# A change to a kernel

A Trainium2 kernel in raw Bass. Each change is traced through the code before it is run; then its result is given, and at the end why.

## The kernel

This version passes the check below. Parts that the changes do not touch are left out, as marked.

~~~python
from contextlib import ExitStack
import concourse.bass as bass
from concourse import mybir
F32 = mybir.dt.float32
BF16 = mybir.dt.bfloat16
FP16 = mybir.dt.float16
U32 = mybir.dt.uint32
ALU = mybir.AluOpType
ACT = mybir.ActivationFunctionType
AX = mybir.AxisListType
P = 128
RING = 4
X_RING = 3
EPS = 1e-5
def preact_involution_kernel(nc, x, dw, a1, gam1, bet1, mu1, var1, pw, a2, gam2, bet2, mu2, var2, W, b, out):
    B, C, H, WD = x.shape
    KK = 9
    NPIX = H * WD
    TILES = B * C // P
    ROWS = 7
    CH = ROWS * WD
    CHUNKS = H // ROWS
    QUARTERS = CHUNKS // 2
    QP = 2 * CH
    QR = 2 * ROWS
    HP, WP = H + 2, WD + 2
    UNITS = QUARTERS * KK
    SLOTS = 3
    JOBS = CHUNKS // 2
    N_GROUP = 2 * NPIX
# ... lines 31 to 37 stand in the diff
        def sb(name, shape, dt):
            return ctx.enter_context(nc.sbuf_tensor(name, shape, dt))
        def sem(name):
            return ctx.enter_context(nc.semaphore(name))
        xb = sb("xb", [P, X_RING, NPIX], F32)
        signs = sb("signs", [P, 2, HP, WP], BF16)
# ... lines 44 to 50 stand in the diff
        ident = sb("ident", [P, P], FP16)
        ident_bf = sb("ident_bf", [P, P], BF16)
        pw_k = sb("pw_k", [P, P], BF16)
        dw_diag = sb("dw_diag", [P, KK, P], BF16)
        pw_block = sb("pw_block", [P, P], BF16)
        pw_a = sb("pw_a", [P, P], BF16)
        pw_b = sb("pw_b", [P, P], BF16)
        ident_sg = sb("ident_sg", [P, P], BF16)
        pw_a_sg = sb("pw_a_sg", [P, P], BF16)
        pw_b_sg = sb("pw_b_sg", [P, P], BF16)
        ident_f32 = sb("ident_f32", [P, P], F32)
        w_t = sb("w_t", [P, KK, C], F32)
        bias = sb("bias", [P, KK], F32)
        col = sb("col", [P, 30], F32)
        minus_half = sb("minus_half", [P, 2], F32)
        minus_k_terms = sb("minus_k_terms", [P, 1], BF16)
        dws = sb("dws", [P, KK], F32)
        RAW = KK * C + C + 2 * KK + 10
        raw = prod[:, 0, 0, 0:RAW]
        LARGE = KK * C + KK
        w_raw, b_raw = raw[:, 0:KK * C], raw[:, KK * C:LARGE]
# ... lines 72 to 78 stand in the diff
         SG, NTAU, A_SC, B_SC, A_BI, B_BI,
         HALF_T0, NEG_HALF_T0, KEEP_A, KEEP_B, STEP_A, STEP_B, W_A, W_B,
         TMP, VE1, VE2,
         SGD, NEG_D, S2_SG, NEG_K, NEG_DK, Z_BI) = range(30)
        SUM0, SH0, NM0, SQ0, SHV0, VAR0, RP0, R0, ZS, ZB, INVZ, RATIO, NEG_ZS, HALF_B = range(14)
        SUM1, SH1, NM1, SQ1, SHV1, VARIANCE1, RP1, QS, QB, B4, INV1, QS_ZS, MEAN1, CEN1 = range(14, 28)
        sums = sb("sums", [P, 2, JOBS], F32)
        scaled = sb("scaled", [P, JOBS], F32)
        def c_(n):
            return col[:, n:n + 1]
        def two(n):
# ... lines 90 to 100 stand in the diff
        sum0_done, nm0_done, sq0_done, var0_done, r0_done = sem("sum0_done"), sem("nm0_done"), sem("sq0_done"), sem("var0_done"), sem("r0_done")
        signs_done, inv_z_done, ratio_done = sem("signs_done"), sem("inv_z_done"), sem("ratio_done")
        sum1_done, nm1_done, sq1_done, var1_done, r1_done = sem("sum1_done"), sem("nm1_done"), sem("sq1_done"), sem("var1_done"), sem("r1_done")
        shuffled = [sem(f"shuffled_{name}") for name in ("mean0", "var0", "mean1", "var1")]
        pow0_done, pow1_done, r0_step, r1_step = sem("pow0_done"), sem("pow1_done"), sem("r0_step"), sem("r1_step")
        last_summed = sem("last_summed")
        q_done, inverse_done, b4_done = sem("q_done"), sem("inverse_done"), sem("b4_done")
        mirrored = [sem("mirrored0"), sem("mirrored1")]
        dw_ready, ab_done, pw_ready, relu_done, h_ready, x1_done = (
            sem("dw_ready"), sem("ab_done"), sem("pw_ready"), sem("relu_done"), sem("h_ready"), sem("x1_done"))
        taps_ready, prod_done = sem("taps_ready"), sem("prod_done")
        summed67, summed45, summed36, summed = sem("summed67"), sem("summed45"), sem("summed36"), sem("summed")
        folded, paired = [sem(f"folded{i}") for i in range(BUFS)], sem("paired")
        mean_added, summed67_first = sem("mean_added"), sem("summed67_first")
        stored = [sem("stored0"), sem("stored1")]
        def wait(eng, s, value):
            if value > 0:
                eng.wait_ge(s, value)
        class Tile:
            def __init__(self, n):
                self.n, self.slot, self.x_slot, self.par = n, n % RING, n % X_RING, n % 2
                self.first, self.last = n == 0, n == TILES - 1
            def count(self, per, plus=0):
# ... lines 124 to 165 stand in the diff
                else:
                    sp.wait_ge(summed, quarter(t, qq) + 1)
                sp.dma_start(out_t[t.n, :, qq * QP:(qq + 1) * QP],
                             ob[:, qq % 2, :]).then_inc(stored[qq % 2], 16)
            def mirror_half(t, half):
                wait(sp, q_done, t.count(2, half + 1))
                for side in range(2):
                    own, other = slice(side * C, side * C + C), slice(P - C - side * C, P - side * C)
# ... lines 174 to 193 stand in the diff
        def _(pool):
# ... lines 195 to 201 stand in the diff
                               pattern=[[-1, P]], channel_multiplier=1).then_inc(ident_ready, 1)
            pool.wait_ge(var_eps_ready, 1)
            pool.tensor_tensor(col[:, RS1:RS2 + 1], col[:, VE1:VE2 + 1], minus_half[:], ALU.pow).then_inc(rs_ready, 1)
            pool.wait_ge(consts_ready, 1)
            def s_(t, n):
                return st[:, t.slot, n:n + 1]
            def rstd(t, shuf, own, other, var, var_done, power, pow_done):
                wait(pool, shuf, t.count(1, 1))
                pool.tensor_scalar(s_(t, var), s_(t, own), s_(t, other), EPS * N_GROUP, ALU.add, ALU.add).then_inc(var_done, 1)
                wait(pool, var_done, t.count(1, 1))
                pool.tensor_tensor(s_(t, power), s_(t, var), minus_half[:, 0:1], ALU.pow).then_inc(pow_done, 1)
            def rstd0(t):
                rstd(t, shuffled[1], SQ0, SHV0, VAR0, var0_done, RP0, pow0_done)
            def rstd1(t):
                rstd(t, shuffled[3], SQ1, SHV1, VARIANCE1, var1_done, RP1, pow1_done)
# ... lines 217 to 242 left out
            def add36(t, qq):
# ... lines 244 to 246 left out
                pool.tensor_tensor(pr[3], pr[3], pr[6], ALU.add).then_inc(summed36, 1)
            def final(t, qq):
                g = quarter(t, qq)
                pr = planes(g)
                wait(pool, stored[qq % 2], t.count(16 * 2, 16 * (qq // 2)))
# ... lines 252 to 293 stand in the diff
                for out_side in range(2):
                    for side in range(2):
# ... lines 296 to 308 stand in the diff
                        own = slice(image * C, image * C + C)
# ... lines 310 to 404 stand in the diff
                acts(s_(t, ZB), s_(t, NM0), ACT.Identity, scale=s_(t, R0), bias=c_(Z_BI))
                acts(s_(t, NEG_ZS), s_(t, ZS), ACT.Copy, scale=-1.0 / N_GROUP).then_inc(r0_done, 1)
                act.wait_ge(r0_done, t.count(1, 1))
                acts(s_(t, HALF_B), s_(t, ZB), ACT.Copy, scale=-0.5 / JOBS)
            def q_pass(t):
                if t.first:
                    act.wait_ge(bias_ready, 1)
                act.wait_ge(pow1_done, t.count(1, 1))
                acts(s_(t, QS), s_(t, RP1), ACT.Copy, scale=float(N_GROUP) ** 0.5).then_inc(r1_step, 1)
                acts(s_(t, MEAN1), s_(t, NM1), ACT.Copy, scale=-1.0)
                act.wait_ge(r1_step, t.count(1, 1))
                acts(s_(t, QS_ZS), s_(t, QS), ACT.Copy, scale=s_(t, ZS))
                acts(s_(t, QB), s_(t, CEN1), ACT.Copy, scale=s_(t, QS)).then_inc(r1_done, 1)
                act.wait_ge(r1_done, t.count(1, 1))
                wait(act, prod_done, t.count(UNITS, -UNITS))
            def q_half(t, half):
                a, z = half * H // 2, (half + 1) * H // 2
                acts(q[:, t.par, 1 + a:1 + z, 1:1 + WD], rows3(xb[:, t.x_slot, :])[:, a:z, :], ACT.Identity,
                     scale=s_(t, QS_ZS), bias=s_(t, QB)).then_inc(q_done, 1)
            def centre_bias(t):
                act.wait_ge(inverse_done, t.count(1, 1))
                acts(s_(t, B4), s_(t, INV1), ACT.Identity, bias=bias[:, 4:5]).then_inc(b4_done, 1)
            def add_mean(t, qq):
                g = quarter(t, qq)
# ... lines 429 to 463 stand in the diff
            steps = [0]
            def then(ins):
                steps[0] += 1
                ins.then_inc(dve_set, 1)
                dve.wait_ge(dve_set, steps[0])
            def s_(t, n):
                return st[:, t.slot, n:n + 1]
            PAIR = [i ^ 1 for i in range(32)]
            def shuffle(t, ready, own, other, shuf):
                wait(dve, ready, t.count(1, 1))
                v.stream_shuffle(s_(t, other), s_(t, own), PAIR).then_inc(shuf, 1)
            def mean0(t):
                shuffle(t, sum0_done, SUM0, SH0, shuffled[0])
            def var0(t):
                shuffle(t, sq0_done, SQ0, SHV0, shuffled[1])
            def mean1(t):
# ... lines 480 to 488 stand in the diff
            then(v.tensor_scalar(c_(SGD), p_(A2), 1.0, -2.0, ALU.is_gt, ALU.mult))
            then(v.tensor_scalar(c_(SGD), c_(SGD), 1.0, None, ALU.add))
            v.tensor_scalar(ident_sg[:], ident[:], c_(SGD), None, ALU.mult).then_inc(signs_ready, 1)
            v.tensor_copy(ident_bf[:], ident[:]).then_inc(signs_ready, 1)
# ... lines 493 to 495 left out
            dve.wait_ge(rs_ready, 1)
            for g, be, mu, rs, s, t in ((GAM1, BET1, MU1, RS1, S1, T1), (GAM2, BET2, MU2, RS2, S2, T2)):
                then(v.tensor_tensor(c_(s), p_(g), c_(rs), ALU.mult))
# ... lines 499 to 505 stand in the diff
            then(v.tensor_scalar(c_(NTAU), c_(NTAU), 1.0, None, ALU.add))
            then(v.tensor_tensor(two(A_SC), two(S1), two(SG), ALU.mult))
            then(v.tensor_scalar(two(A_BI), two(SG), c_(T1), None, ALU.mult))
            then(v.tensor_scalar(c_(HALF_T0), c_(T1), 0.0, 0.5, ALU.is_equal, ALU.mult))
            v.tensor_scalar(c_(NEG_HALF_T0), c_(HALF_T0), -1.0, None, ALU.mult)
            v.tensor_scalar(two(KEEP_A), two(A_BI), 0.0, None, ALU.is_le)
            v.tensor_scalar(c_(TMP), c_(HALF_T0), -1.0, 1.0, ALU.mult, ALU.add)
            then(v.tensor_scalar(two(STEP_A), two(A_SC), 0.0, c_(HALF_T0), ALU.not_equal, ALU.mult))
# ... lines 514 to 520 stand in the diff
            then(v.tensor_tensor(c_(NEG_K), c_(NEG_K), c_(STEP_A), ALU.add))
            then(v.tensor_tensor(minus_k_terms[:], c_(NEG_K), c_(STEP_B), ALU.add))
            then(v.tensor_scalar(c_(NEG_D), p_(A2), -1.0, None, ALU.add))
# ... lines 524 to 549 stand in the diff
            def ratio(t):
                dve.wait_ge(inv_z_done, t.count(1, 1))
                v.tensor_scalar(s_(t, RATIO), s_(t, INVZ), c_(S2_SG), None, ALU.mult).then_inc(ratio_done, 1)
            def x1_sum(t, j):
                if j == 0:
# ... lines 555 to 561 stand in the diff
                v.reciprocal(s_(t, INV1), s_(t, QS)).then_inc(inverse_done, 1)
            def product(t, u):
                qq, k = divmod(u, KK)
                dy, dx = divmod(k, 3)
                if u == 0:
                    dve.wait_ge(q_done, t.count(2, 2))
                if u == 4:
                    dve.wait_ge(b4_done, t.count(1, 1))
                g = quarter(t, qq)
                if k == 0:
                    wait(dve, folded[g % BUFS], 16 * (g // BUFS))
                if k == 3:
# ... lines 574 to 580 stand in the diff
                    psum.rearrange("p j (a b) -> p j a b", b=WD),
                    s_(t, B4) if k == 4 else bias[:, k:k + 1],
                    q[:, t.par, r:r + QR, dx:dx + WD].rearrange("p (j a) b -> p j a b", j=2),
                    ALU.add, ALU.mult).then_inc(prod_done, 1)
            def pair(t, qq):
                g = quarter(t, qq)
                if on_pool(g):
# ... lines 588 to 594 stand in the diff
                pr = prod[:, g % BUFS, :, :]
                dve.wait_ge(prod_done, KK * (g + 1))
                v.tensor_tensor(pr[:, 0:3, :], pr[:, 0:3, :], pr[:, 3:6, :], ALU.add).then_inc(last_summed, 1)
                dve.wait_ge(last_summed, 1)
                dve.wait_ge(mean_added, g // 2 + 1)
                v.tensor_tensor(pr[:, 0:3, :], pr[:, 0:3, :], pr[:, 6:9, :], ALU.add).then_inc(last_summed, 1)
                dve.wait_ge(last_summed, 2)
                v.tensor_tensor(pr[:, 0, :], pr[:, 0, :], pr[:, 1, :], ALU.add).then_inc(last_summed, 1)
# ... lines 603 to 649 stand in the diff
MEAN_DELAY = 11
ADD45_DELAY = 18
ADD36_DELAY = 20
OUT_DELAY = 22
# ... lines 654 to 672 left out
~~~

## The check

Each version is built for the chip and then run in the instruction-level simulator with its race detector on. The run must end, and the outputs must be finite and agree with the reference within bounds. A version can fail by a data race, a semaphore race, a deadlock, NaN or inf, wrong values, a read of memory that it has not written, or a refusal by the build. The simulator fills memory that was never written with NaN and refuses most reads of bytes that still belong to an earlier tile.

## Change 1, to the kernel above

~~~diff
--- before.py
+++ after.py
@@ -31,7 +31,7 @@
     BUFS = 3
     PLANES = 9
     PAIR_K = KK - 1
-    assert P == 2 * C and UNITS % SLOTS == 0 and CH <= 512
+    assert P == 2 * C and CH <= 512
     x_t = x.rearrange("(n s) c h w -> n (s c) (h w)", s=2)
     out_t = out.rearrange("(n s) c h w -> n (s c) (h w)", s=2)
     with ExitStack() as ctx:
@@ -44,7 +44,7 @@
         q = sb("q", [P, 2, HP, WP], F32)
         mirror = sb("mirror", [P, 2, QUARTERS, ROWS, WP], F32)
         unused = sb("unused", [P, NPIX], BF16)
-        ab = sb("ab", [P, 2, 2, CH], BF16)
+        ab = sb("ab", [P, 2, 2, 2, CH], BF16)
         prod = sb("prod", [P, BUFS, PLANES, QP], F32)
         ob = sb("ob", [P, 2, QP], F32)
         st = sb("st", [P, RING, 28], F32)
@@ -72,7 +72,7 @@
         pw_raw, dw_raw = raw[:, LARGE:LARGE + C], raw[:, LARGE + C:LARGE + C + KK]
         prm = raw[:, RAW - 10:RAW]
         tap_ps = ctx.enter_context(nc.psum_tensor("tap_ps", [P, SLOTS, 2, 512], F32))
-        conv_ps = ctx.enter_context(nc.psum_tensor("conv_ps", [P, 2, 512], F32))
+        dw_ps = ctx.enter_context(nc.psum_tensor("dw_ps", [P, 2, 512], F32))
         A1, GAM1, BET1, MU1, VAR1, A2, GAM2, BET2, MU2, VAR2 = range(10)
         (RS1, RS2,
          S1, SA, T1, S2, T2,
@@ -90,11 +90,10 @@
             return col[:, n:n + 2]
         def p_(n):
             return prm[:, n:n + 1]
-        params_in, bn2_in, weights_in = sem("params_in"), sem("bn2_in"), sem("weights_in")
-        w_in, w_both_in = sem("w_in"), sem("w_both_in")
+        signed_in, bn1_in, bn2_in, w_in = sem("signed_in"), sem("bn1_in"), sem("bn2_in"), sem("w_in")
         ident_ready, pads_ready, half_ready = sem("ident_ready"), sem("pads_ready"), sem("half_ready")
         pool_set, dve_set, act_set = sem("pool_set"), sem("dve_set"), sem("act_set")
-        var_eps_ready, rs_ready, signs_ready = sem("var_eps_ready"), sem("rs_ready"), sem("signs_ready")
+        var_eps_ready, rs_ready, signs_ready, signs_set = sem("var_eps_ready"), sem("rs_ready"), sem("signs_ready"), sem("signs_set")
         bias_ready, w_turned, pw_turned, k_ready, pwk_ready = sem("bias_ready"), sem("w_turned"), sem("pw_turned"), sem("k_ready"), sem("pwk_ready")
         consts_ready, w_copied = sem("consts_ready"), sem("w_copied")
         x_loaded = [sem(f"x_loaded{i}") for i in range(X_RING)]
@@ -124,42 +123,60 @@
                 return self.n * per + plus
             def rounds(self, per=16):
                 return (self.n // X_RING + 1) * per
-        def program(step):
-            for i in range(-3, TILES + 1):
-                step(*(Tile(i + d) if 0 <= i + d < TILES else None for d in range(-1, 4)))
+        def tiles(place, g, delay=0):
+            for n in range(TILES):
+                if UNITS * n + EARLY.get(n, {}).get(place, COURSE[place]) + delay == g:
+                    yield Tile(n)
+        def jobs(g, delay):
+            for j in range(JOBS):
+                for t in tiles(f"job{j}", g, delay):
+                    yield t, j
+        def quarters(g, delay):
+            qq, rest = divmod(g - delay, KK)
+            if not rest and 0 <= qq < TILES * QUARTERS:
+                yield Tile(qq // QUARTERS), qq % QUARTERS
+        def taps(g):
+            if 0 <= g < TILES * UNITS:
+                yield Tile(g // UNITS), g % UNITS
+        units = range(-2 * UNITS - 4, TILES * UNITS + 2 * UNITS)
         def quarter(t, qq):
             return t.n * QUARTERS + qq
         def on_pool(g):
             return g % 2 == 1
         def planes(g):
             return [prod[:, g % BUFS, n, :] for n in range(PLANES)]
-        def due(u, delay, first, every, count, now, later):
-            for piece in range(count):
-                at = first + every * piece + delay
-                tile = now if at < UNITS else later
-                if tile and at % UNITS == u:
-                    yield tile, piece
-        def jobs_due(u, delay, mid, front):
-            return due(u, delay, FIRST_JOB, JOB_EVERY, JOBS, front, mid)
-        def quarters_due(u, delay, done, taps):
-            return due(u, delay, 0, KK, QUARTERS, taps, done)
+        def slots_in_turn():
+            freed, holder, found = {}, [None] * SLOTS, {}
+            for g in units:
+                for t, j in jobs(g, X1_DELAY):
+                    freed["job", t.count(JOBS, j)] = len(freed)
+                for t, u in taps(g):
+                    if u % KK != PAIR_K or on_pool(g // KK):
+                        freed["tap", g] = len(freed)
+                for t, qq in quarters(g, KK):
+                    if not on_pool(quarter(t, qq)):
+                        freed["tap", KK * quarter(t, qq) + PAIR_K] = len(freed)
+            for g in units:
+                uses = [("tap", g) for _ in taps(g)] + [("job", t.count(JOBS, j)) for t, j in jobs(g, PW_DELAY)]
+                for use in uses:
+                    slot = min(range(SLOTS), key=lambda s: freed.get(holder[s], -1))
+                    found[use] = slot, holder[slot]
+                    holder[slot] = use
+            return found
+        slots = slots_in_turn()
         def rows3(ap):
             return ap.rearrange("p (a b) -> p a b", b=WD)
         block = ctx.enter_context(nc.Block())
         @block.sync
         def _(sp):
-            for n, v in enumerate((a1, gam1, bet1, mu1, var1)):
-                sp.dma_start(prm[0:C, n:n + 1], v.rearrange("(c a) -> c a", a=1)).then_inc(params_in, 16)
-            sp.dma_start(pw_raw[0:C, :], pw).then_inc(params_in, 16)
-            sp.dma_start(dw_raw[0:C, :], dw.rearrange("c a i j -> c (a i j)")).then_inc(params_in, 16)
+            sp.dma_start(dw_raw, dw.rearrange("c a i j -> c (a i j)").unsqueeze(0).broadcast_to([2, C, KK])).then_inc(signed_in, 16)
+            sp.dma_start(pw_raw, pw.unsqueeze(0).broadcast_to([2, C, C])).then_inc(signed_in, 16)
             sp.dma_start(xb[:, 0, :], x_t[0]).then_inc(x_loaded[0], 16)
-            sp.dma_start(w_raw[0:C, :].rearrange("c (k i) -> c k i", k=KK), W.rearrange("(c k) i -> c k i", k=KK)).then_inc(w_in, 16)
-            sp.dma_start(b_raw[0:C, :], b.rearrange("(c k) -> c k", k=KK)).then_inc(w_in, 16)
-            sp.wait_ge(params_in, 16 * 7)
-            sp.wait_ge(bn2_in, 16 * 5)
-            sp.dma_start(raw[C:P, LARGE:RAW], raw[0:C, LARGE:RAW]).then_inc(weights_in, 16)
-            sp.wait_ge(w_in, 16 * 2)
-            sp.dma_start(raw[C:P, 0:LARGE], raw[0:C, 0:LARGE]).then_inc(w_both_in, 16)
+            sp.dma_start(w_raw.rearrange("p (k i) -> p k i", k=KK),
+                         W.rearrange("(c k) i -> c k i", k=KK).unsqueeze(0).broadcast_to([2, C, KK, C])).then_inc(w_in, 16)
+            sp.dma_start(b_raw, b.rearrange("(c k) -> c k", k=KK).unsqueeze(0).broadcast_to([2, C, KK])).then_inc(w_in, 16)
+            for n in range(1, X_RING):
+                sp.dma_start(xb[:, n, :], x_t[n]).then_inc(x_loaded[n], 16)
             def store(t, qq):
                 if t.last and qq == QUARTERS - 1:
                     sp.wait_ge(last_summed, 4)
@@ -174,20 +191,20 @@
                     for qq in range(half * 2, half * 2 + 2):
                         first = (2 * qq + side) * ROWS + 1
                         sp.dma_start(mirror[own, t.par, qq, :, :], q[other, t.par, first:first + ROWS, :]).then_inc(mirrored[half], 16)
-            def step(done, taps, mid, front, load):
-                if load and not load.first:
-                    wait(sp, q_done, load.count(2, -4))
-                    sp.dma_start(xb[:, load.x_slot, :],
-                                 x_t[load.n]).then_inc(x_loaded[load.x_slot], 16)
-                for u in range(UNITS):
-                    for t, qq in quarters_due(u, OUT_DELAY + 1, done, taps):
-                        store(t, qq)
-                    for half in range(2):
-                        if mid and u == Q_AT[half] + 1:
-                            if half == 0:
-                                wait(sp, taps_ready, mid.count(UNITS, -UNITS))
-                            mirror_half(mid, half)
-            program(step)
+            def load(t):
+                sp.wait_ge(q_done, t.count(2, 2 - 2 * X_RING))
+                sp.dma_start(xb[:, t.x_slot, :], x_t[t.n]).then_inc(x_loaded[t.x_slot], 16)
+            for g in units:
+                for t, qq in quarters(g, OUT_DELAY + 1):
+                    store(t, qq)
+                for half in range(2):
+                    for t in tiles(f"q{half}", g, 1):
+                        if half == 0:
+                            wait(sp, taps_ready, t.count(UNITS, -UNITS))
+                        mirror_half(t, half)
+                for t in tiles("load", g):
+                    if t.n >= X_RING:
+                        load(t)
             for s in stored:
                 sp.wait_ge(s, 16 * 2 * TILES)
         @block.gpsimd
@@ -195,7 +212,7 @@
             pool.memset(minus_half[:], -0.5).then_inc(pool_set, 1)
             pool.memset(ident[:], 0.0).then_inc(pool_set, 1)
             for n, v in enumerate((a2, gam2, bet2, mu2, var2)):
-                pool.dma_start(prm[0:C, 5 + n:6 + n], v.rearrange("(c a) -> c a", a=1)).then_inc(bn2_in, 16)
+                pool.dma_start(prm[:, 5 + n:6 + n], v.rearrange("(o c a) -> o c a", o=1, a=1).broadcast_to([2, C, 1])).then_inc(bn2_in, 16)
             pool.memset(pw_block[:], 0.0).then_inc(half_ready, 1)
             pool.wait_ge(pool_set, 2)
             pool.affine_select(out=ident[:], in_=ident[:], compare_op=ALU.not_equal, fill=1.0, base=0,
@@ -252,42 +269,48 @@
                 pool.wait_ge(summed45, g + 1)
                 pool.wait_ge(summed36, g + 1)
                 pool.tensor_tensor(ob[:, qq % 2, :], pr[3], pr[4], ALU.add).then_inc(summed, 1)
-            def step(done, taps, mid, front, load):
-                for u in range(UNITS):
-                    for what, delay in ((fold, FOLD_DELAY), (add67, ADD67_DELAY), (add68, ADD68_DELAY), (add45, ADD45_DELAY), (add36, ADD36_DELAY),
-                                        (final, OUT_DELAY)):
-                        for t, qq in quarters_due(u, delay, done, taps):
-                            if not (t.last and qq == QUARTERS - 1):
-                                what(t, qq)
-                    if front and u == R0_AT:
-                        rstd0(front)
-                    if mid and u == R1_AT:
-                        rstd1(mid)
-            program(step)
+            for g in units:
+                for what, delay in ((fold, FOLD_DELAY), (add67, ADD67_DELAY), (add68, ADD68_DELAY), (add45, ADD45_DELAY),
+                                    (add36, ADD36_DELAY), (final, OUT_DELAY)):
+                    for t, qq in quarters(g, delay):
+                        if not (t.last and qq == QUARTERS - 1):
+                            what(t, qq)
+                for t in tiles("rstd0", g):
+                    rstd0(t)
+                for t in tiles("rstd1", g):
+                    rstd1(t)
         @block.tensor
         def _(pe):
             pe.wait_ge(ident_ready, 1)
             pe.wait_ge(signs_ready, 3)
-            pe.matmul(conv_ps[:, 0, 0:P], pw_block[:], ident_bf[:], start=True, stop=True)
-            pe.matmul(conv_ps[:, 0, P:2 * P], pw_block[:], ident_sg[:], start=True, stop=True).then_inc(pw_turned, 1)
+            pe.matmul(tap_ps[:, 2, 0, 0:P], pw_block[:], ident_bf[:], start=True, stop=True)
+            pe.matmul(tap_ps[:, 2, 0, P:2 * P], pw_block[:], ident_sg[:], start=True, stop=True).then_inc(pw_turned, 1)
             pe.wait_ge(pwk_ready, 1)
-            pe.matmul(conv_ps[:, 1, 0:1], pw_k[:], minus_k_terms[:], start=True, stop=True).then_inc(k_ready, 1)
-            pe.wait_ge(consts_ready, 1)
+            pe.matmul(tap_ps[:, 2, 1, 0:1], pw_k[:], minus_k_terms[:], start=True, stop=True).then_inc(k_ready, 1)
             def turn_w():
                 pe.wait_ge(bias_ready, 1)
                 for k in range(KK):
                     for side in range(2):
                         own = slice(side * C, side * C + C)
-                        last = pe.matmul(tap_ps[own, 0, k // 8, (k % 8) * C:(k % 8) * C + C], w_raw[own, k * C:k * C + C],
+                        last = pe.matmul(tap_ps[own, 1, k // 8, (k % 8) * C:(k % 8) * C + C], w_raw[own, k * C:k * C + C],
                                          ident_f32[own, own], start=True, stop=True)
                 last.then_inc(w_turned, 1)
+            def wait_slot(kind, number):
+                before = slots[kind, number][1]
+                if before is None:
+                    return
+                was, n = before
+                if was == "job":
+                    pe.wait_ge(x1_done, n + 1)
+                elif n % KK == PAIR_K and not on_pool(n // KK):
+                    pe.wait_ge(paired, n // KK // 2 + 1)
+                else:
+                    pe.wait_ge(prod_done, n + 1)
             def unit(t, u):
                 qq, k = divmod(u, KK)
-                before = t.count(UNITS, u - SLOTS)
-                if before % KK == PAIR_K and not on_pool(before // KK):
-                    wait(pe, paired, before // KK // 2 + 1)
-                else:
-                    wait(pe, prod_done, before + 1)
+                g = t.count(UNITS, u)
+                slot = slots["tap", g][0]
+                wait_slot("tap", g)
                 for half in range(2):
                     if u == half * UNITS // 2:
                         pe.wait_ge(mirrored[half], t.count(64, 64))
@@ -296,13 +319,13 @@
                         own, to = slice(side * C, side * C + C), slice(out_side * C, out_side * C + C)
                         first = (2 * qq + side) * ROWS + 1
                         moving = q[own, t.par, first:first + ROWS, 1:1 + WD] if side == out_side else mirror[own, t.par, qq, :, 1:1 + WD]
-                        mm = pe.matmul(rows3(tap_ps[to, u % SLOTS, side, 0:CH]), w_t[own, k, :], moving, start=True, stop=True)
+                        mm = pe.matmul(rows3(tap_ps[to, slot, side, 0:CH]), w_t[own, k, :], moving, start=True, stop=True)
                 mm.then_inc(taps_ready, 1)
             def depthwise(t, j, taps):
                 if j == 0 and taps.start == 0:
                     pe.wait_ge(signs_done, t.count(1, 1))
                 if taps.start == 0:
-                    wait(pe, x1_done, t.count(JOBS, j))
+                    wait(pe, ab_done, t.count(JOBS, j))
                 for k in taps:
                     dy, dx = divmod(k, 3)
                     for image in range(2):
@@ -310,95 +333,110 @@
                         for chunk in range(2):
                             to = slice(chunk * C, chunk * C + C)
                             first = (2 * j + chunk) * ROWS + dy
-                            mm = pe.matmul(rows3(conv_ps[to, image, 0:CH]), dw_diag[own, k, own],
+                            mm = pe.matmul(rows3(dw_ps[to, image, 0:CH]), dw_diag[own, k, own],
                                            signs[own, t.par, first:first + ROWS, dx:dx + WD],
                                            start=(k == 0), stop=(k == KK - 1))
                 if taps.stop == KK:
                     mm.then_inc(dw_ready, 1)
             def pointwise(t, j):
+                slot = slots["job", t.count(JOBS, j)][0]
+                if t.first and j == 0:
+                    pe.wait_ge(consts_ready, 1)
+                    pe.wait_ge(w_copied, 1)
+                wait_slot("job", t.count(JOBS, j))
                 pe.wait_ge(ab_done, t.count(JOBS, j + 1))
                 for n, pw_n in enumerate((pw_a, pw_b)):
                     for chunk in range(2):
                         own = slice(chunk * C, chunk * C + C)
                         for image in range(2):
                             to = slice(image * C, image * C + C)
-                            mm = pe.matmul(conv_ps[to, chunk, 0:CH], pw_n[own, own], ab[own, n, image, :],
+                            mm = pe.matmul(tap_ps[to, slot, chunk, 0:CH], pw_n[own, own], ab[own, j % 2, n, image, :],
                                            start=(n == 0), stop=(n == 1))
                 mm.then_inc(pw_ready, 1)
             def add_h(t, j):
+                slot = slots["job", t.count(JOBS, j)][0]
                 pe.wait_ge(relu_done, t.count(JOBS, j + 1))
                 for n, pw_n in enumerate((pw_a_sg, pw_b_sg)):
                     for chunk in range(2):
                         own = slice(chunk * C, chunk * C + C)
                         for image in range(2):
                             to = slice(image * C, image * C + C)
-                            mm = pe.matmul(conv_ps[to, chunk, 0:CH], pw_n[own, own], ab[own, n, image, :],
+                            mm = pe.matmul(tap_ps[to, slot, chunk, 0:CH], pw_n[own, own], ab[own, j % 2, n, image, :],
                                            start=False, stop=(n == 1), skip_group_check=True)
                 mm.then_inc(h_ready, 1)
-            def step(done, taps, mid, front, load):
-                for u in range(UNITS):
-                    if mid and mid.first and u == TURN_AT:
-                        turn_w()
-                    if taps and taps.first and u == 0:
-                        pe.wait_ge(w_copied, 1)
-                    if taps:
-                        unit(taps, u)
-                    for part in range(3):
-                        for t, j in jobs_due(u, part, mid, front):
-                            depthwise(t, j, range(3 * part, 3 * part + 3))
-                    for t, j in jobs_due(u, PW_DELAY, mid, front):
-                        pointwise(t, j)
-                    for t, j in jobs_due(u, ADD_H_DELAY, mid, front):
-                        add_h(t, j)
-            program(step)
+            turn_w()
+            for g in units:
+                for t, u in taps(g):
+                    unit(t, u)
+                for part in range(3):
+                    for t, j in jobs(g, part):
+                        depthwise(t, j, range(3 * part, 3 * part + 3))
+                for t, j in jobs(g, PW_DELAY):
+                    pointwise(t, j)
+                for t, j in jobs(g, ADD_H_DELAY):
+                    add_h(t, j)
         @block.scalar
         def _(act):
             def acts(o, i, f, **kw):
                 return nc.scalar.activation(o, i, f, **kw)
-            act.wait_ge(weights_in, 16)
+            for n, v in enumerate((a1, gam1, bet1, mu1, var1)):
+                nc.scalar.dma_start(prm[:, n:n + 1], v.rearrange("(o c a) -> o c a", o=1, a=1).broadcast_to([2, C, 1])).then_inc(bn1_in, 16)
+            act.wait_ge(signed_in, 16 * 2)
             act.wait_ge(half_ready, 1)
             acts(dws[:], dw_raw, ACT.Sign).then_inc(act_set, 1)
             acts(pw_block[0:C, 0:C], pw_raw[0:C, :], ACT.Sign)
             acts(pw_block[C:P, C:P], pw_raw[C:P, :], ACT.Sign).then_inc(signs_ready, 1)
             def s_(t, n):
                 return st[:, t.slot, n:n + 1]
+            junk = [None]
+            def junk_free(done, value):
+                if junk[0]:
+                    act.wait_ge(*junk[0])
+                junk[0] = done, value
             def conv_act(t, j):
                 act.wait_ge(dw_ready, t.count(JOBS, j + 1))
-                acts(ab[:, 0, :, :], conv_ps[:, :, 0:CH], ACT.Sign, scale=c_(A_SC), bias=c_(A_BI))
-                acts(ab[:, 1, :, :], conv_ps[:, :, 0:CH], ACT.Sign, scale=c_(B_SC), bias=c_(B_BI)).then_inc(ab_done, 1)
+                wait(act, h_ready, t.count(JOBS, j - 1))
+                if t.first and j == 0:
+                    act.wait_ge(signs_set, 1)
+                acts(ab[:, j % 2, 0, :, :], dw_ps[:, :, 0:CH], ACT.Sign, scale=c_(A_SC), bias=c_(A_BI))
+                acts(ab[:, j % 2, 1, :, :], dw_ps[:, :, 0:CH], ACT.Sign, scale=c_(B_SC), bias=c_(B_BI)).then_inc(ab_done, 1)
             def relu_act(t, j):
+                slot = slots["job", t.count(JOBS, j)][0]
                 act.wait_ge(pw_ready, t.count(JOBS, j + 1))
-                acts(conv_ps[:, :, 0:CH], conv_ps[:, :, 0:CH], ACT.Relu, scale=c_(NEG_D), bias=c_(NEG_DK)).then_inc(relu_done, 1)
+                bank = tap_ps[:, slot, :, 0:CH]
+                acts(bank, bank, ACT.Relu, scale=c_(NEG_D), bias=c_(NEG_DK)).then_inc(relu_done, 1)
             def sum0(t):
                 act.wait_ge(x_loaded[t.x_slot], t.rounds())
-                wait(act, sq1_done, t.count(1, -1))
+                junk_free(sum0_done, t.count(1, 1))
                 acts(unused[:], xb[:, t.x_slot, :], ACT.Copy, scale=-1.0 / N_GROUP, accum_out=s_(t, SUM0)).then_inc(sum0_done, 1)
             def square0(t):
-                act.wait_ge(shuffled[0], t.count(1, 1))
-                acts(s_(t, NM0), s_(t, SUM0), ACT.Identity, bias=s_(t, SH0)).then_inc(nm0_done, 1)
-                act.wait_ge(nm0_done, t.count(1, 1))
+                junk_free(sq0_done, t.count(1, 1))
                 acts(unused[:], xb[:, t.x_slot, :], ACT.Square, bias=s_(t, NM0), accum_out=s_(t, SQ0)).then_inc(sq0_done, 1)
             def sum1(t):
                 act.wait_ge(x1_done, t.count(JOBS, JOBS))
                 wait(act, sum1_done, t.count(1, 0))
                 acts(scaled[:], sums[:, t.par, :], ACT.Identity, scale=s_(t, NEG_ZS), bias=s_(t, HALF_B),
                      accum_out=s_(t, SUM1)).then_inc(sum1_done, 1)
-            def square1(t, front):
+            def square1(t):
                 act.wait_ge(shuffled[2], t.count(1, 1))
                 acts(s_(t, NM1), s_(t, SUM1), ACT.Identity, bias=s_(t, SH1)).then_inc(nm1_done, 1)
                 act.wait_ge(nm1_done, t.count(2, 1))
                 acts(s_(t, CEN1), s_(t, ZB), ACT.Identity, bias=s_(t, NM1)).then_inc(nm1_done, 1)
                 act.wait_ge(nm1_done, t.count(2, 2))
-                if front:
-                    act.wait_ge(sq0_done, front.count(1, 1))
-                else:
-                    wait(act, sq1_done, t.count(1, 0))
+                junk_free(sq1_done, t.count(1, 1))
                 acts(unused[:], xb[:, t.x_slot, :], ACT.Square, scale=s_(t, ZS), bias=s_(t, CEN1), accum_out=s_(t, SQ1)).then_inc(sq1_done, 1)
             def sign0(t):
+                act.wait_ge(shuffled[0], t.count(1, 1))
+                acts(s_(t, NM0), s_(t, SUM0), ACT.Identity, bias=s_(t, SH0)).then_inc(nm0_done, 1)
+                act.wait_ge(nm0_done, t.count(1, 1))
                 wait(act, dw_ready, t.count(JOBS, -JOBS))
+                if t.first:
+                    act.wait_ge(pads_ready, 8)
                 acts(signs[:, t.par, 1:1 + H, 1:1 + WD], rows3(xb[:, t.x_slot, :]), ACT.Sign, bias=s_(t, NM0)).then_inc(signs_done, 1)
             def scales0(t):
                 act.wait_ge(pow0_done, t.count(1, 1))
+                if t.first:
+                    act.wait_ge(consts_ready, 1)
                 acts(s_(t, R0), s_(t, RP0), ACT.Copy, scale=float(N_GROUP) ** 0.5)
                 acts(s_(t, ZS), s_(t, RP0), ACT.Copy, scale=float(N_GROUP) ** 0.5, bias=1.0).then_inc(r0_step, 1)
                 act.wait_ge(r0_step, t.count(1, 1))
@@ -429,35 +467,22 @@
                 if on_pool(g):
                     act.wait_ge(prod_done, KK * (g + 1))
                     acts(prod[:, g % BUFS, 8, :], prod[:, g % BUFS, 8, :], ACT.Identity, bias=s_(t, MEAN1)).then_inc(mean_added, 1)
-            sum0(Tile(0))
-            square0(Tile(0))
-            act.wait_ge(pads_ready, 2)
-            sign0(Tile(0))
-            act.wait_ge(consts_ready, 1)
-            def step(done, taps, mid, front, load):
-                for u in range(UNITS):
-                    for t, qq in quarters_due(u, MEAN_DELAY, done, taps):
-                        add_mean(t, qq)
-                    for t, j in jobs_due(u, AB_DELAY, mid, front):
-                        conv_act(t, j)
-                    for t, j in jobs_due(u, RELU_DELAY, mid, front):
-                        relu_act(t, j)
-                    if front:
-                        for at, what in ((SUM0_AT, sum0), (SQUARE0_AT, square0), (SIGN0_AT, sign0), (SCALES0_AT, scales0)):
-                            if u == at and not (front.first and what is not scales0):
-                                what(front)
-                    if mid and u == SUM1_AT:
-                        sum1(mid)
-                    if mid and u == B4_AT + 1:
-                        centre_bias(mid)
-                    if mid and u == SQUARE1_AT:
-                        square1(mid, front)
-                    if mid and u == Q_AT[0]:
-                        q_pass(mid)
-                    for half in range(2):
-                        if mid and u == Q_AT[half]:
-                            q_half(mid, half)
-            program(step)
+            for g in units:
+                for t, qq in quarters(g, MEAN_DELAY):
+                    add_mean(t, qq)
+                for t, j in jobs(g, AB_DELAY):
+                    conv_act(t, j)
+                for t, j in jobs(g, RELU_DELAY):
+                    relu_act(t, j)
+                for place, what in (("sum0", sum0), ("sign0", sign0), ("square0", square0), ("scales0", scales0),
+                                    ("sum1", sum1), ("square1", square1), ("q0", q_pass)):
+                    for t in tiles(place, g):
+                        what(t)
+                for half in range(2):
+                    for t in tiles(f"q{half}", g):
+                        q_half(t, half)
+                for t in tiles("inverse", g, 1):
+                    centre_bias(t)
         @block.vector
         def _(dve):
             v = nc.vector
@@ -480,9 +505,12 @@
                 shuffle(t, sum1_done, SUM1, SH1, shuffled[2])
             def var1(t):
                 shuffle(t, sq1_done, SQ1, SHV1, shuffled[3])
-            v.memset(signs[:], 0.0).then_inc(pads_ready, 1)
-            v.memset(q[:], 0.0).then_inc(pads_ready, 1)
-            dve.wait_ge(weights_in, 16)
+            for edge in (signs, q):
+                for line in (0, HP - 1):
+                    v.memset(edge[:, :, line, :], 0.0).then_inc(pads_ready, 1)
+                    v.memset(edge[:, :, 1:HP - 1, line], 0.0).then_inc(pads_ready, 1)
+            dve.wait_ge(bn1_in, 16 * 5)
+            dve.wait_ge(bn2_in, 16 * 5)
             v.tensor_scalar(c_(VE1), p_(VAR1), EPS, None, ALU.add)
             v.tensor_scalar(c_(VE2), p_(VAR2), EPS, None, ALU.add).then_inc(var_eps_ready, 1)
             dve.wait_ge(ident_ready, 1)
@@ -499,7 +527,6 @@
                 then(v.tensor_tensor(c_(TMP), c_(s), p_(mu), ALU.mult))
                 then(v.tensor_tensor(c_(t), p_(be), c_(TMP), ALU.subtract))
             then(v.tensor_tensor(c_(SA), c_(S1), p_(A1), ALU.mult))
-            mean0(Tile(0))
             then(v.tensor_scalar(c_(SG), c_(S1), 0.0, 2.0, ALU.is_ge, ALU.mult))
             then(v.tensor_scalar(c_(SG), c_(SG), -1.0, None, ALU.add))
             then(v.tensor_scalar(c_(NTAU), c_(SA), 0.0, -2.0, ALU.is_ge, ALU.mult))
@@ -514,7 +541,7 @@
             v.tensor_scalar(two(W_A), two(SG), c_(TMP), None, ALU.mult)
             v.scalar_tensor_tensor(c_(A_BI), c_(A_SC), c_(NEG_HALF_T0), c_(A_BI), ALU.mult, ALU.add)
             then(v.scalar_tensor_tensor(c_(B_BI), c_(B_SC), c_(HALF_T0), c_(B_BI), ALU.mult, ALU.add))
-            v.tensor_tensor(two(A_SC), two(A_SC), two(KEEP_A), ALU.mult)
+            v.tensor_tensor(two(A_SC), two(A_SC), two(KEEP_A), ALU.mult).then_inc(signs_set, 1)
             v.tensor_tensor(two(STEP_A), two(STEP_A), two(SG), ALU.mult)
             then(v.tensor_scalar(c_(NEG_K), c_(T1), 0.0, None, ALU.is_gt))
             then(v.scalar_tensor_tensor(c_(NEG_K), c_(T1), 0.0, c_(NEG_K), ALU.is_lt, ALU.subtract))
@@ -524,26 +551,25 @@
             then(v.tensor_tensor(c_(NEG_D), c_(NEG_D), c_(SGD), ALU.mult))
             v.tensor_tensor(c_(S2_SG), c_(S2), c_(SGD), ALU.mult)
             dve.wait_ge(pw_turned, 1)
-            v.tensor_copy(pw_k[:], conv_ps[:, 0, 0:P]).then_inc(pwk_ready, 1)
-            v.tensor_scalar(pw_a[:], conv_ps[:, 0, 0:P], c_(W_A), None, ALU.mult)
-            v.tensor_scalar(pw_b[:], conv_ps[:, 0, 0:P], c_(W_B), None, ALU.mult)
-            v.tensor_scalar(pw_a_sg[:], conv_ps[:, 0, P:2 * P], c_(W_A), None, ALU.mult)
-            v.tensor_scalar(pw_b_sg[:], conv_ps[:, 0, P:2 * P], c_(W_B), None, ALU.mult)
+            v.tensor_copy(pw_k[:], tap_ps[:, 2, 0, 0:P]).then_inc(pwk_ready, 1)
+            v.tensor_scalar(pw_a[:], tap_ps[:, 2, 0, 0:P], c_(W_A), None, ALU.mult)
+            v.tensor_scalar(pw_b[:], tap_ps[:, 2, 0, 0:P], c_(W_B), None, ALU.mult)
+            v.tensor_scalar(pw_a_sg[:], tap_ps[:, 2, 0, P:2 * P], c_(W_A), None, ALU.mult)
+            v.tensor_scalar(pw_b_sg[:], tap_ps[:, 2, 0, P:2 * P], c_(W_B), None, ALU.mult)
             dve.wait_ge(k_ready, 1)
-            then(v.tensor_copy(c_(NEG_K), conv_ps[:, 1, 0:1]))
+            then(v.tensor_copy(c_(NEG_K), tap_ps[:, 2, 1, 0:1]))
             v.tensor_tensor(c_(NEG_DK), c_(NEG_D), c_(NEG_K), ALU.mult)
             then(v.tensor_tensor(c_(TMP), c_(NEG_K), c_(S2), ALU.mult))
             v.tensor_tensor(c_(Z_BI), c_(T2), c_(TMP), ALU.add).then_inc(consts_ready, 1)
             dve.wait_ge(consts_ready, 1)
-            dve.wait_ge(pads_ready, 2)
-            var0(Tile(0))
-            dve.wait_ge(w_both_in, 16)
+            dve.wait_ge(pads_ready, 8)
+            dve.wait_ge(w_in, 16 * 2)
             v.tensor_copy(ident_f32[:], ident[:])
             v.tensor_copy(bias[:], b_raw).then_inc(bias_ready, 1)
             def copy_w():
                 dve.wait_ge(w_turned, 1)
-                v.tensor_copy(w_t[:, 0:8, :].rearrange("p k c -> p (k c)"), tap_ps[:, 0, 0, :])
-                v.tensor_copy(w_t[:, 8, :], tap_ps[:, 0, 1, 0:C]).then_inc(w_copied, 1)
+                v.tensor_copy(w_t[:, 0:8, :].rearrange("p k c -> p (k c)"), tap_ps[:, 1, 0, :])
+                v.tensor_copy(w_t[:, 8, :], tap_ps[:, 1, 1, 0:C]).then_inc(w_copied, 1)
             def inv_z(t):
                 dve.wait_ge(r0_step, t.count(1, 1))
                 v.reciprocal(s_(t, INVZ), s_(t, ZS)).then_inc(inv_z_done, 1)
@@ -555,7 +581,8 @@
                     dve.wait_ge(ratio_done, t.count(1, 1))
                 dve.wait_ge(h_ready, t.count(JOBS, j + 1))
                 xj = xb[:, t.x_slot, j * QP:(j + 1) * QP].rearrange("p (a n) -> p a n", a=2)
-                v.scalar_tensor_tensor(xj, conv_ps[:, :, 0:CH], s_(t, RATIO), xj, ALU.mult, ALU.add,
+                slot = slots["job", t.count(JOBS, j)][0]
+                v.scalar_tensor_tensor(xj, tap_ps[:, slot, :, 0:CH], s_(t, RATIO), xj, ALU.mult, ALU.add,
                                        accum_out=sums[:, t.par, j:j + 1]).then_inc(x1_done, 1)
             def centre_bias(t):
                 wait(dve, r1_step, t.count(1, 1))
@@ -574,7 +601,7 @@
                     wait(dve, summed, g - BUFS + 1)
                 dve.wait_ge(taps_ready, t.count(UNITS, u + 1))
                 r = qq * QR + dy
-                psum = tap_ps[:, u % SLOTS, :, 0:CH]
+                psum = tap_ps[:, slots["tap", t.count(UNITS, u)][0], :, 0:CH]
                 place = psum if k == PAIR_K and not on_pool(g) else prod[:, g % BUFS, k, :].rearrange("p (j n) -> p j n", j=2)
                 v.scalar_tensor_tensor(
                     place.rearrange("p j (a b) -> p j a b", b=WD),
@@ -588,7 +615,7 @@
                     return
                 dve.wait_ge(prod_done, KK * (g + 1))
                 into = prod[:, g % BUFS, 7, :].rearrange("p (j n) -> p j n", j=2)
-                v.scalar_tensor_tensor(into, tap_ps[:, (KK * g + PAIR_K) % SLOTS, :, 0:CH], s_(t, MEAN1), into,
+                v.scalar_tensor_tensor(into, tap_ps[:, slots["tap", KK * g + PAIR_K][0], :, 0:CH], s_(t, MEAN1), into,
                                        ALU.add, ALU.add).then_inc(paired, 1)
             def last_quarter(t):
                 ob_n, g = (QUARTERS - 1) % 2, quarter(t, QUARTERS - 1)
@@ -603,47 +630,40 @@
                 dve.wait_ge(last_summed, 3)
                 dve.wait_ge(stored[ob_n], t.count(16 * 2, 16))
                 v.tensor_tensor(ob[:, ob_n, :], pr[:, 2, :], pr[:, 0, :], ALU.add).then_inc(last_summed, 1)
-            def step(done, taps, mid, front, load):
-                for u in range(UNITS):
-                    if mid and mid.first and u == TURN_AT + 2:
-                        copy_w()
-                    for t, j in jobs_due(u, X1_DELAY, mid, front):
-                        x1_sum(t, j)
-                    if taps:
-                        product(taps, u)
-                    for t, qq in quarters_due(u, KK, done, taps):
-                        pair(t, qq)
-                    for at, who, what in ((MEAN0_AT, front, mean0), (VAR0_AT, front, var0), (MEAN1_AT, mid, mean1),
-                                          (VAR1_AT, mid, var1), (B4_AT, mid, centre_bias),
-                                          (INV_Z_AT, front, inv_z), (RATIO_AT, front, ratio)):
-                        if u == at and who and not (who.first and what in (mean0, var0)):
-                            what(who)
-            program(step)
+            mean0(Tile(0))
+            copy_w()
+            for g in units:
+                for t, j in jobs(g, X1_DELAY):
+                    x1_sum(t, j)
+                for t, u in taps(g):
+                    product(t, u)
+                for t, qq in quarters(g, KK):
+                    pair(t, qq)
+                for place, what in (("mean0", mean0), ("var0", var0), ("mean1", mean1), ("var1", var1),
+                                    ("inverse", centre_bias), ("inv_z", inv_z), ("ratio", ratio)):
+                    for t in tiles(place, g):
+                        what(t)
             last_quarter(Tile(TILES - 1))
-FIRST_JOB = 20
-JOB_EVERY = 9
-AB_DELAY = 3
+COURSE = {
+    "load": 3 * -36 - 7, "sum0": -73, "mean0": -72, "sign0": -71, "square0": -64, "var0": -62, "rstd0": -61, "scales0": -59,
+    "inv_z": -57, "ratio": -55, "job0": -50, "job1": -41, "job2": -32, "job3": -23,
+    "sum1": -16, "mean1": -16, "square1": -15, "var1": -13, "rstd1": -12, "q0": -10, "q1": -9, "inverse": -9,
+}
+EARLY = {
+    0: {"sum0": -70, "mean0": -100, "sign0": -68, "square0": -67, "var0": -66, "rstd0": -66, "scales0": -62, "inv_z": -61,
+        "ratio": -60, "job0": -65, "job1": -62, "job2": -59, "job3": -56, "sum1": -48, "mean1": -48, "square1": -47, "var1": -46,
+        "rstd1": -46, "q0": -45, "q1": -44, "inverse": -44},
+    1: {"sum0": -76, "mean0": -75, "sign0": -74, "square0": -73, "var0": -72, "rstd0": -71, "scales0": -70, "inv_z": -69,
+        "ratio": -68, "job0": -32, "job1": -27, "job2": -22, "job3": -17, "sum1": -10, "mean1": -10, "square1": -9, "var1": -8,
+        "rstd1": -8, "q0": -6, "q1": -5, "inverse": -5},
+    2: {"sum0": -64, "mean0": -63, "sign0": -59, "square0": -54, "var0": -52, "rstd0": -51, "scales0": -50, "inv_z": -49,
+        "ratio": -48, "job0": -43, "job1": -36, "job2": -29, "job3": -22},
+}
+AB_DELAY = 1
+RELU_DELAY = 3
 PW_DELAY = 5
-RELU_DELAY = 6
 ADD_H_DELAY = 7
-X1_DELAY = 5
-TURN_AT = 27
-SUM0_AT = 0
-MEAN0_AT = 2
-SQUARE0_AT = 9
-SIGN0_AT = 9
-VAR0_AT = 11
-R0_AT = 13
-SCALES0_AT = 18
-INV_Z_AT = 19
-RATIO_AT = 20
-SUM1_AT = 19
-MEAN1_AT = 18
-SQUARE1_AT = 20
-VAR1_AT = 21
-R1_AT = 22
-Q_AT = (27, 28)
-B4_AT = 29
+X1_DELAY = 6
 FOLD_DELAY = 6
 ADD67_DELAY = 11
 ADD68_DELAY = 14
~~~

### Trace

1. Hunks in order.
- Assert loses `UNITS % SLOTS == 0`. `ab` gains a job-parity axis. `conv_ps` becomes `dw_ps`, with `tap_ps` also carrying jobs.
- Semaphores: `params_in`, `weights_in`, `w_both_in` go; `signed_in`, `bn1_in`, `signs_set` come.
- `program` gives way to generators over `units`, plus `slots_in_turn`.
- sp: broadcast loads, early `xb` loads, `load`. pool: bn2 broadcast, new loop.
- PE: prologue in slot 2, `turn_w` in slot 1, `wait_slot`, pointwise/add_h in slots.
- ACT: bn1 DMAs, `junk_free`, `NM0` moved to `sign0`, new loop. DVE: edge memsets, `mean0(Tile(0))` and `copy_w()` before the loop.
- Constants become `COURSE`/`EARLY`.

2. Sizes. C=64; the schedule fits H=WD=56: CH=392, QP=784, UNITS=36, JOBS=QUARTERS=4. `ab` grows 3136 B to 6272 B; the printed SBUF tensors come to about 202,600 B, below about 208 KiB. PSUM: 6 + 2 = 8 banks.

3. Broadcast loads. `dw_raw` is [128,9], its source [2,64,9] with a zero-step leading dim. Element counts agree and order is (s c), matching partitions 0–63 and 64–127. A source may repeat, by the Trainium skill's page on DMA. Whether the builder wants equal ranks is not printed; no fault follows from the lines. Counts: `signed_in` 2×16, `bn1_in` 5×16, `bn2_in` 5×16, `w_in` 2×16. Each waiter waits for the full total.

4. Prologue. PE waits `signs_ready` 3: two DVE, one ACT. ACT needs `signed_in` and `half_ready`. DVE needs `pw_turned`, then `k_ready`; PE gives both. DVE reaches `bias_ready`, which frees `turn_w`. DVE `mean0(Tile(0))` waits `sum0_done`, ACT's first loop action (g=-70), needing only x. `copy_w` waits `w_turned`. No cycle. `ident_f32` is written before the `bias` copy that signals.
PE dropped its prologue `consts_ready` wait, but `turn_w` waits the later `bias_ready`, and pointwise waits both `consts_ready` and `w_copied`, so slots 1 and 2 are free before ring use.

5. Does ACT read constants too early? `conv_act` waits `signs_set`, raised on the last write of `two(A_SC)`; `B_BI` was completed by a `then` before it. `relu_act` reads `NEG_DK` without a direct wait, but `pw_ready` follows PE's `consts_ready` wait. `scales0` waits `consts_ready`. `q_pass` waits `bias_ready`.

6. Edges. `signs` and `q`: lines 0 and 57 in full, then columns 0 and 57 of rows 1..56: all pads. 2×2×2 = 8 increments, and ACT and DVE wait for 8. The interior is written before it is read.

7. Tile 0 jobs start at -65, -62, -59, -56. ACT order: AB0(-64), RELU0(-62), AB1(-61), RELU1(-59), AB2(-58). PE order: DW0, DW1, PW0(-60), DW2 part 0 (needs AB1), ADD_H0(-58), PW1(-57), DW3 (needs AB2). RELU0 waits PW0, which precedes DW2, so AB1 follows. AB2 waits `h_ready` 1, and ADD_H0 needs only RELU0. RELU2 waits PW2, which needs AB2 and RELU1. This closes despite the ACT delays being smaller than PE's. `ab[j % 2]` reuse is covered by the `h_ready` wait two jobs back.

8. Slots. Uses go in PE order: tap g, then job J at J+5. DVE frees job J at J+6 before that tap; an even quarter's tap p=18m+8 is freed after tap p+1.
Ordinary: the job takes tap J+3's slot, J+6 takes J+4's, J+7 takes J+5's, J+8 takes the job's. ADD_H is at J+7, so `x1_done` can be met.
Could a tap at J+7 take the job's slot? Yes if J+5 is a pair tap: at J+7 the holders are p, J+6 and the job, and the job is freed first. `unit` at J+7 precedes `add_h` at J+7, giving deadlock. That needs J ≡ 3 mod 18.
Jobs: tile 1 at 4, 9, 14, 19 (4, 9, 14, 1 mod 18); tile 2 at 29, 36, 43, 50 (11, 0, 7, 14); later tiles -50, -41, -32, -23 (4, 13, 4, 13). None is 3.
J ≡ 4: p=J+4; J+6 takes J+5, J+7 takes p, J+8 takes the job. `paired` comes at DVE J+5, before x1. J=19: p=J+7; J+8 takes the job, then J+9 takes J+6, J+10 takes J+8, J+11 takes p. Closed.

9. Is slot reuse ordered? `wait_slot` names the holder's last reader: `x1_done`, `paired` or `prod_done`, each raised by DVE in its own order. ACT's relu precedes `add_h`, which precedes x1. Relu writes fp32 to PSUM. In pointwise, bank `chunk` is fed only from row tile `chunk`; in `dw_ps`, bank `image` only from row tile `image`, so the PSUM page's row-tile hazard is not opened. `add_h` without start adds where pointwise set the bits, and no other group enters that slot.

10. Loads. Tile n waits `q_done` 2n-4: both halves of tile n-3, the last xb reader. n=4: sp at g=29 waits tile 1's q1 at ACT 31; that needs no sp work still behind it (tile 2 is loaded; mirror 1 comes at 31), so it closes. n=5: 65 after 63. Later: 36n-115 after 36n-117. Tile 3 `sum0` at 35 follows load at -7.

11. Statistics. Tile 2: sum0 8, mean0 9, sign0 13, square0 18, var0 20, rstd0 21, scales0 22, inv_z 23, ratio 24, job0 29. DVE at 9 waits ACT 8, behind RELU at 7, which waits PE at 9; PE needs only earlier products. Tile 1: job3 19, x1 at 25, sum1/mean1 26, square1 27, var1/rstd1 28, q0 30, mirror 31, first tap 36. Steady: x1 -17, sum1 -16, q0 -10, inverse -9, bias -8, needed at tap 4. `junk_free` waits on ACT's own earlier accumulations. Tile 0's `mean0` at -100 lies below the range start -76, so it runs once, by hand.

12. Reuse. `signs[par]`: `sign0` waits `dw_ready` 4n-4. `raw` lies in `prod[:,0,0]`; the first product follows `taps_ready`, after `turn_w`. `xb` in-place x1 follows `ratio`, hence `sq0_done`, and `h_ready`, hence the sign read.

13. Weighing. The riskiest new access is a tap overwriting a job's slot, with a deadlock one residue away; `wait_slot` and the job places in `COURSE`/`EARLY` close it. The residual doubt is the builder's view of the broadcast shapes. A pass is forecast.

Verdict before the run: it passes the check (chance of passing: 80 in 100).

### Result

The version passed the check.

## Why change 1 passed

A near version deadlocked:

~~~text
DeadlockException: Deadlock detected!
simulate(): machine quiescent with 45 timeline(s) still parked — deadlock:
  core 0 I-1388: parked on SemWait { wait: SyncWait { sync_type: semaphore, id: 129, ant_name: Some("signs_done"), wait_mode: sem_ge_imm, wait_value: Some(1), wait_reg: None }, receive_overhead_ns: 29 }
  core 0 I-1405: parked on Devic
~~~

From that version to this one:

~~~diff
--- before.py
+++ after.py
@@ -286,7 +286,6 @@
             pe.matmul(tap_ps[:, 2, 0, 0:P], pw_block[:], ident_bf[:], start=True, stop=True)
             pe.matmul(tap_ps[:, 2, 0, P:2 * P], pw_block[:], ident_sg[:], start=True, stop=True).then_inc(pw_turned, 1)
-            def turn_k():
-                pe.wait_ge(pwk_ready, 1)
-                pe.matmul(tap_ps[:, 2, 1, 0:1], pw_k[:], minus_k_terms[:], start=True, stop=True).then_inc(k_ready, 1)
+            pe.wait_ge(pwk_ready, 1)
+            pe.matmul(tap_ps[:, 2, 1, 0:1], pw_k[:], minus_k_terms[:], start=True, stop=True).then_inc(k_ready, 1)
             def turn_w():
                 pe.wait_ge(bias_ready, 1)
@@ -366,4 +365,5 @@
                                            start=False, stop=(n == 1), skip_group_check=True)
                 mm.then_inc(h_ready, 1)
+            turn_w()
             for g in units:
                 for t, u in taps(g):
@@ -372,7 +372,4 @@
                     for t, j in jobs(g, part):
                         depthwise(t, j, range(3 * part, 3 * part + 3))
-                        if t.first and j == 0 and part == 2:
-                            turn_k()
-                            turn_w()
                 for t, j in jobs(g, PW_DELAY):
                     pointwise(t, j)
@@ -634,4 +631,6 @@
                 dve.wait_ge(stored[ob_n], t.count(16 * 2, 16))
                 v.tensor_tensor(ob[:, ob_n, :], pr[:, 2, :], pr[:, 0, :], ALU.add).then_inc(last_summed, 1)
+            mean0(Tile(0))
+            copy_w()
             for g in units:
                 for t, j in jobs(g, X1_DELAY):
@@ -645,6 +644,4 @@
                     for t in tiles(place, g):
                         what(t)
-                        if t.first and what is mean0:
-                            copy_w()
             last_quarter(Tile(TILES - 1))
 COURSE = {
@@ -654,5 +651,5 @@
 }
 EARLY = {
-    0: {"sum0": -70, "mean0": -69, "sign0": -68, "square0": -67, "var0": -66, "rstd0": -66, "scales0": -62, "inv_z": -61,
+    0: {"sum0": -70, "mean0": -100, "sign0": -68, "square0": -67, "var0": -66, "rstd0": -66, "scales0": -62, "inv_z": -61,
         "ratio": -60, "job0": -65, "job1": -62, "job2": -59, "job3": -56, "sum1": -48, "mean1": -48, "square1": -47, "var1": -46,
         "rstd1": -46, "q0": -45, "q1": -44, "inverse": -44},
~~~

The easiest place to break was the prologue, where DVE and PE depend on each other. DVE stops at `dve.wait_ge(k_ready, 1)` before its loop, and tile 0's `mean0` is issued only after that wait. In this version PE gives `k_ready` before any job: `pe.wait_ge(pwk_ready, 1)` and the `minus_k_terms` matmul stand straight after the `pw_turned` matmuls.

The near version put that pair in `turn_k()`, called after part 2 of tile 0's first depthwise job. Part 0 begins with `pe.wait_ge(signs_done, t.count(1, 1))`. `signs_done` comes from ACT's `sign0`, which first waits `shuffled[0]`. DVE's `mean0` raises that, and it sat behind the `k_ready` wait. PE, ACT and DVE therefore wait in a ring. The message's I-1388, parked on `signs_done` with wait value 1, is very likely PE's link; the other links are read from the code, as the message is cut off.

The deciding rule comes from the code: an engine stopped at a wait issues nothing behind it, so a signal must not depend on work queued after its own waiter. The kernel before the change likewise gave `k_ready` ahead of PE's jobs; it also issued `mean0(Tile(0))` early in DVE's constants, ahead of the `k_ready` wait.

On a chip. No chip run of this version is shown, and a pass in the simulator leaves that open.

The trace in hindsight. The forecast was right. Step 4 decided it: it followed `pw_turned`, `k_ready`, `bias_ready` and `w_turned` and found no ring, because PE gives `k_ready` before its loop. It did not name `signs_done`, the link on which the near version stopped.

The slot residues recount: only J ≡ 3 mod 18 lets a tap take a job's slot ahead of that job's `add_h`, and no tile 1, tile 2 or later job has it. The SBUF sum recounts to 202,602 B at the assumed shape.

Step 2's shape is inferred, not printed. Step 13 ranked slot theft above the prologue. The pass settles the doubt over broadcast shapes. The deadlock at J ≡ 3 is not run.

To carry over. When a one-time matmul is moved behind a main-loop job on PE, follow that job's first wait back through each engine, and check that no engine must first pass a wait on the moved matmul's own signal.
